# A change to a kernel

A Trainium2 kernel in raw Bass. Each change is traced through the code before it is run; then its result is given, and at the end why.

## The inputs

From the reference program:

~~~python
kernel_name = 'mk_adaln_d1_jaxref_r4_8d4f0b'
~~~

The reference program's inputs, by name, type and shape:

~~~text
L0_attn_x: float32 [8, 512, 256]
L0_attn_Wq: float32 [256, 256]
L0_attn_bq: float32 [256]
L0_attn_Wk: float32 [256, 256]
L0_attn_bk: float32 [256]
L0_attn_Wv: float32 [256, 256]
L0_attn_bv: float32 [256]
L0_attn_Wo: float32 [256, 256]
L0_attn_bo: float32 [256]
L0_ffn_weight: float32 [256, 256]
L0_ffn_bias: float32 [256]
L0_c: float32 [8, 256]
L0_wmod: float32 [256, 1536]
~~~

## The kernel

This version passes the check below. Parts that the changes do not touch are left out, as marked.

~~~python
from contextlib import ExitStack
import concourse.bass as bass
from concourse import mybir
ALU = mybir.AluOpType
ACT = mybir.ActivationFunctionType
F32 = mybir.dt.float32
F32R = mybir.dt.float32r
BF16 = mybir.dt.bfloat16
F8 = mybir.dt.float8e4
AX_X = mybir.AxisListType.X
P = 128
HEADS = 16
LN_EPS = 1e-5
BLOCK = 32
FP6_MAX = 7.5
MX_EPS = 1e-30
TO_E4M3 = 64.0
TIE_DOWN = -(2.0 ** -21) / TO_E4M3
def adaln_block(nc, x, wq, bq, wk, bk, wv, bv, wo, bo, wf, bf, cond, wmod, out):
    B, L, D = x.shape
    NT = L // P
    NC = D // P
    DH = D // HEADS
    HC = HEADS // NC
    INV_SCALE = 1.0 / float(DH) ** 0.5
    NB = D // BLOCK
    MODS = wmod.shape[1] // D
    assert P % DH == 0 and L == 512 and D == 256
    OFFS = [0]
    while 2 * max(OFFS[-1], 1) < L or OFFS[-1] == 0:
        OFFS.append(max(1, 2 * OFFS[-1]))
    NO = len(OFFS)
    assert NO == 10
# ... lines 34 to 39 stand in the diff
    NADD = NO - 1
    LAST_POOL = [3, 4, 5]
# ... lines 42 to 44 left out
    NSPLIT = 3
    NX1 = 3
# ... lines 47 to 50 left out
    with ExitStack() as ctx:
        def sb(name, shape, dt=F32):
            return ctx.enter_context(nc.sbuf_tensor(name, shape, dt))
        def sem(name):
            return ctx.enter_context(nc.semaphore(name))
        ps01, ps23, ps45, ps67 = (ctx.enter_context(nc.psum_tensor(f"ps{i}", [P, 2, 512], F32)) for i in range(4))
        ident = sb("ident", [P, P])
# ... lines 58 to 61 left out
        ones3 = sb("ones3", [NSPLIT, L], BF16)
        w_raw = sb("w_raw", [P, 5, NC, D])
        wT = sb("wT", [P, 5, NC, D])
        bias_rows = sb("bias_rows", [3 * NC, P])
        bias_cols = sb("bias_cols", [P, 3 * NC])
# ... lines 67 to 71 left out
        pv_buf = sb("pv_buf", [P, RING + NRING, NT, D])
# ... lines 73 to 75 left out
        bias_att = sb("bias_att", [NSPLIT, D], BF16)
        bias_ffn = sb("bias_ffn", [NSPLIT, D], BF16)
# ... lines 78 to 84 left out
        dump = sb("dump", [P, NT, D])
# ... lines 86 to 92 left out
        v_mean = sb("v_mean", [P, NC])
        attnT = w_raw[:, 0:2, :, :].rearrange("p a c k -> p (a c k)").rearrange("p (c l) -> p c l", l=L)
        sum1, negmean1, sq1, var1, rstd1, shift1 = (sb(nm, [P, NT]) for nm in
                                                    ("sum1", "negmean1", "sq1", "var1", "rstd1", "shift1"))
        sum2, negmean2, sq2, var2, rstd2, shift2 = (sb(nm, [P, NT]) for nm in
# ... lines 98 to 100 left out
        prod = sb("prod", [P, NO, NC, L])
        score_buf = sb("score_buf", [P, 2 * L])
        s_sb, s2_sb = score_buf[:, 0:L], score_buf[:, L:2 * L]
        d = score_buf[:, 0:NT * NS * HEADS].rearrange("p (t s h) -> p t s h", s=NS, h=HEADS)
# ... lines 105 to 111 stand in the diff
        scores = ps67[:, :, :].rearrange("p k (t c) -> p (k t) c", c=TCOL)[:, :, 0:NS * HEADS].rearrange(
            "p t (s h) -> p t s h", h=HEADS)
        wo_g = sb("wo_g", [P, NC, D])
        wf_g = sb("wf_g", [P, NC, D])
        x_res = sb("x_res", [P, NT, D])
        x1 = sb("x1", [P, NX1, NT, D])
# ... lines 118 to 123 stand in the diff
        xdT = w_raw[:, 2:4, :, :].rearrange("p a c k -> p (a c k)").rearrange("p (c l) -> p c l", l=L)
        outb = sb("outb", [P, NT, D])
        cond_sb, cond_e, cond_r, silu = (h2[0:B, i, :] for i in range(NT))
        brow = zq[0:B, 0:2 * D].rearrange("b (i c) -> b i c", c=D)
        sgn, mag = outb[0:B, 0:2, :], outb[0:B, 2:4, :]
# ... lines 129 to 134 stand in the diff
        s_spill = sem("modulation_spilled")
        s_const = sem("constants_made")
        s_cset = sem("setup_dve_step")
        s_aset = sem("setup_act_step")
        s_pset = sem("setup_pe_step")
        s_wTe = sem("weights_transposed")
# ... lines 141 to 148 left out
        s_xres = sem("x_res_loaded")
        s_out = sem("out_stored")
# ... lines 151 to 154 left out
        s_ln2 = sem("layer_norm2_act_step")
        s_ln2d = sem("layer_norm2_dve_step")
        s_var2 = sem("layer_norm2_variance_ready")
        s_rs2 = sem("layer_norm2_pool_step")
# ... lines 159 to 166 stand in the diff
        s_hcen = sem("centred_h_ready")
        s_vp = sem("v_in_psum")
# ... lines 169 to 172 left out
        s_prod = sem("qk_products_ready")
# ... lines 174 to 179 left out
        s_d = sem("scores_less_max")
        s_e = sem("exps_ready")
        s_w = sem("weights_normalised")
# ... lines 183 to 186 left out
        s_vm = sem("v_mean_ready")
        s_attp = sem("attention_in_psum")
# ... lines 189 to 194 stand in the diff
        s_x1n = sem("x1_norm_ready")
        s_mod = sem("x1_norm_scaled")
        s_h2 = sem("h2_ready")
        s_z = sem("zq_ready")
        s_q8 = sem("q8_ready")
# ... lines 200 to 214 stand in the diff
        TAIL = LAST - 3
        def has(i):
            return 0 <= i < B
        def upto(i):
            return min(max(i, 0), B)
        def by_token(ps):
            return ps[:, :, :].rearrange("p k (t c) -> p (k t) c", c=D)
        def over(small, n):
            return small.unsqueeze(2).broadcast_to([small.shape[0], small.shape[1], n])
# ... lines 224 to 240 left out
        def _(sp):
# ... lines 242 to 275 left out
            def load_row_ga(b):
                if b > 0:
                    sp.wait_ge(s_wog, b)
# ... lines 279 to 292 stand in the diff
                sp.dma_start(tokens(v_dram.ap()[b % 2, P:]), v_base[:, b % 2, :, :]).then_inc(s_vout, 16)
                sp.wait_ge(s_vout, 16 * b + 16)
            def shift_v(b, n):
                i = SHIFTED.index(n)
                if b > 0:
                    sp.wait_ge(s_pv, NO * (b - 1) + n + 1)
                first = P - OFFS[n]
                sp.dma_start(v_shift[:, i, :, :],
                             tokens(v_dram.ap()[b % 2, first:first + L])).then_inc(s_shift[i], 16)
            def store(b):
                sp.wait_ge(s_outb, 2 * b + 2)
                sp.dma_start(tokens(out[b]), outb[:, :, :]).then_inc(s_out, 16)
            def store_last(half_):
                sp.wait_ge(s_outb, 2 * LAST + half_ + 1)
# ... lines 307 to 375 left out
        def _(pool):
# ... lines 377 to 402 left out
            nc.gpsimd.tensor_tensor(fold[:, :].rearrange("p (i h) -> p i h", h=HEADS), first, second,
                                    ALU.add).then_inc(s_const, 1)
            def split_gated_biases():
                pool.wait_ge(s_cset, SETUP_ROWS)
                nc.gpsimd.tensor_copy(split8[:, 0], gated8[:, :, :]).then_inc(s_split, 1)
                pool.wait_ge(s_split, 1)
                nc.gpsimd.tensor_tensor(rest8[:, :, :], gated8[:, :, :], split8[:, 0], ALU.subtract).then_inc(s_split, 1)
# ... lines 410 to 412 left out
                nc.gpsimd.tensor_tensor(rest8[:, :, :], rest8[:, :, :], split8[:, 1], ALU.subtract).then_inc(s_split, 1)
                pool.wait_ge(s_split, 4)
                nc.gpsimd.tensor_copy(split8[:, 2], rest8[:, :, :]).then_inc(s_split, 1)
            def gate_projection(b):
                pool.wait_ge(s_rowga, 16 * b + 16)
# ... lines 418 to 424 stand in the diff
                pool.wait_ge(s_rowgb, 16 * b + 16)
                if b == 0:
                    pool.wait_ge(s_wTe, 5)
                else:
                    pool.wait_ge(s_ffp, 2 * b)
                nc.gpsimd.tensor_tensor(wf_g[:, :, :], wT[:, 4, :, :],
                                        row_gb[:, :, :].broadcast_to([P, NC, D]), ALU.mult).then_inc(s_wfg, 1)
            def rstd_before(b):
# ... lines 433 to 436 left out
                pool.wait_ge(s_rs1, NRS1 * b + 1)
                nc.gpsimd.tensor_tensor(shift1[:, :], negmean1[:, :], rstd1[:, :], ALU.mult).then_inc(s_rs1, 1)
# ... lines 439 to 443 left out
            def add(b, n):
                t = tiles_of(n)
                pool.wait_ge(s_pv, NO * b + n + 1)
                if n > 1:
                    pool.wait_ge(s_add, NADD * b + n - 1)
                dst = pv_buf[:, b % 2, t:NT, :]
                nc.gpsimd.tensor_tensor(dst, dst, ring(b, n)[:, t:NT, :], ALU.add).then_inc(s_add, 1)
            def add_last(n):
                pool.wait_ge(s_pv, NO * LAST + n + 1)
# ... lines 453 to 455 left out
                nc.gpsimd.tensor_tensor(dst, dst, ring(LAST, n), ALU.add).then_inc(s_add, 1)
            for b in STEPS:
# ... lines 458 to 461 left out
                if has(b - 3):
                    gate_ffn(b - 3)
                if has(b):
                    add(b, 1)
# ... lines 466 to 477 stand in the diff
                    add(b, 7)
                    add(b, 8)
                    add(b, 9)
# ... lines 481 to 493 left out
        def _(pe):
# ... lines 495 to 507 left out
            def weight_transposes(i):
# ... lines 509 to 516 left out
                for k in range(NC):
                    for c in range(NC):
                        mm = nc.tensor.transpose(ps[:, k, P * c:P * c + P], w_raw[:, i, c, P * k:P * k + P],
                                                 ident[:, :])
                mm.then_inc(s_pset, 1)
            weight_transposes(1)
            weight_transposes(0)
            pe.wait_ge(s_cset, 5)
            for j in range(2 * NC):
                mm = nc.tensor.transpose(ps23[:, 1, B * j:B * j + B], mod[:, j // NC, P * (j % NC):P * (j % NC) + P],
                                         ident[0:B, 0:B])
            pe.wait_ge(s_small, 48)
            mm = nc.tensor.transpose(ps23[:, 1, 64:64 + 3 * NC], bias_rows[:, :], ident[0:3 * NC, 0:3 * NC])
            mm.then_inc(s_pset, 1)
            def other_modulation():
                pe.wait_ge(s_wmod[1], 16)
                pe.wait_ge(s_wTe, 2)
# ... lines 534 to 539 stand in the diff
                if b == 0:
                    pe.wait_ge(s_cset, SETUP_COLS)
                else:
                    pe.wait_ge(s_v, NC * b - c)
                for t in range(NT):
                    mm = nc.tensor.transpose(ps23[:, c, P * t:P * t + P], x_norm[:, t, P * c:P * c + P], ident[:, :])
                mm.then_inc(s_hTp, 1)
            def k_rows(b, j):
                if j == 1:
                    pe.wait_ge(s_hT, NC * (b + 1))
                    if b == 0:
                        pe.wait_ge(s_wTe, 1)
                    if b == 1:
                        pe.wait_ge(s_s, 2)
                for k in range(NC):
                    mm = nc.tensor.matmul(ps23[:, j, :], wT[:, 1, k, P * j:P * j + P], hT[:, k, :],
                                          start=(k == 0), stop=(k == NC - 1))
                mm.then_inc(s_kp, 1)
# ... lines 558 to 571 stand in the diff
                    pe.wait_ge(s_wTe, 3)
                    pe.wait_ge(s_k, NC)
# ... lines 574 to 576 left out
                for k2 in (1, 0):
                    for t in (2 * k2, 2 * k2 + 1):
                        col = TILE[t][1]
                        for k in range(NC):
                            mm = nc.tensor.matmul(ps23[:, k2, col:col + D], h_cen[:, k, P * t:P * t + P],
# ... lines 582 to 601 stand in the diff
                else:
# ... lines 603 to 610 stand in the diff
                if which == 0:
                    if b == 0:
                        pe.wait_ge(s_const, CONST_ALL)
# ... lines 614 to 617 left out
                if which < 2:
                    for c in range(NC):
                        for g, n in enumerate(SETS[which]):
                            mm = nc.tensor.matmul(ps23[32 * g:32 * g + 32, 1, :], sel_sum[:, which, c, :],
                                                  prod[:, n, c, :], start=(c == 0 and which == 0),
                                                  stop=(c == NC - 1 and which == 1), skip_group_check=True)
                else:
# ... lines 625 to 629 left out
                    for c in range(NC):
                        for i, n in enumerate(SETS[which]):
                            g = 2 * c + i
                            mm = nc.tensor.matmul(ps23[32 * g:32 * g + 32, 0, :], sel_sum[:, 0, c, :],
                                                  prod[:, n, c, :], start=True, stop=True, skip_group_check=True)
                if which:
# ... lines 636 to 651 stand in the diff
                for t in range(NT):
                    col = TCOL * (t % 2) + P
                    mm = nc.tensor.matmul(ps67[:, t // 2, col:col + 2 * HEADS], s2_sb[:, P * t:P * t + P], fold[:, :],
                                          start=True, stop=True, skip_group_check=True)
# ... lines 656 to 677 stand in the diff
                    pe.wait_ge(s_prod, NO * B)
                    pe.wait_ge(s_xdT, b)
                for t in range(NT):
                    for c in range(NC):
                        mm = nc.tensor.transpose(ps[:, c, P * t:P * t + P], xd[:, t, P * c:P * c + P], ident[:, :])
                mm.then_inc(s_xdTp, 1)
            def ffn(b, half_):
                ps = ps67 if b < TAIL else ps23
# ... lines 686 to 704 stand in the diff
                if pre:
# ... lines 706 to 727 stand in the diff
                    weight_transposes(4)
                if pre:
                    head_sums(b + 1, 0)
                if post:
                    ffn(b - 3, 0)
                    ffn(b - 3, 1)
# ... lines 734 to 745 stand in the diff
            ffn(LAST - 3, 1)
            v_means(LAST)
            xd_transposes(LAST - 2)
# ... lines 749 to 759 left out
        def _(act):
# ... lines 761 to 774 left out
            def sums_before(b):
# ... lines 776 to 778 left out
                ins.then_inc(s_ln1, 1)
            def squares_before(b):
                act.wait_ge(s_ln1, NLN1 * (b - 1) + 1)
                act.wait_ge(s_rs1, NRS1 * b)
                nc.scalar.activation(negmean1[:, :], sum1[:, :], ACT.Copy, scale=-1.0 / D).then_inc(s_ln1, 1)
                act.wait_ge(s_ln1, NLN1 * (b - 1) + 2)
                for t in range(NT):
                    ins = nc.scalar.activation(dump[:, t, :], x_in[:, t, :], ACT.Square, bias=negmean1[:, t:t + 1],
                                               accum_out=sq1[:, t:t + 1])
                ins.then_inc(s_ln1, 1)
                act.wait_ge(s_ln1, NLN1 * (b - 1) + 3)
                nc.scalar.activation(var1[:, :], sq1[:, :], ACT.Copy, scale=1.0 / D, bias=LN_EPS).then_inc(s_var1, 1)
            def norm_before(b):
                act.wait_ge(s_rs1, NRS1 * (b + 1))
# ... lines 793 to 815 stand in the diff
                if b > 0:
                    act.wait_ge(s_h2, b)
                norm(x1[:, b % NX1], x1_norm, rstd2, shift2, s_x1n)
            def h_modulated(b, c):
                act.wait_ge(s_hTp, NC * (b + 1) - c)
                if b == 0:
                    act.wait_ge(s_cset, SETUP_COLS)
# ... lines 823 to 828 left out
                nc.scalar.activation(hT[:, c, :], ps23[:, c, :], ACT.Identity, scale=mod_cols[:, NC + c:NC + c + 1],
                                     bias=mod_cols[:, c:c + 1],
                                     accum_out=h_sum[:, b % 4, c:c + 1]).then_inc(s_hT, 1)
            def centre_h(b):
# ... lines 833 to 836 left out
                nc.scalar.activation(h_off[:, :], h_sum[:, b % 4, :], ACT.Copy, scale=-1.0 / L).then_inc(s_hoff, 1)
                act.wait_ge(s_hoff, b + 1)
# ... lines 839 to 849 stand in the diff
                    act.wait_ge(s_prod, NO * (b - 1))
                nc.scalar.activation(kT[:, b % 2, j, :], ps23[:, j, :], ACT.Identity,
                                     bias=bias_cols[:, j:j + 1]).then_inc(s_k, 1)
            def evacuate_v(b):
                if b > 1:
                    act.wait_ge(s_pv, NO * (b - 1))
                for i, k2 in enumerate((1, 0)):
                    act.wait_ge(s_vp, NC * b + i + 1)
                    nc.scalar.activation(v_base[:, b % 2, 2 * k2:2 * k2 + 2, :],
                                         ps23[:, k2, :].rearrange("p (t c) -> p t c", c=D), ACT.Copy).then_inc(s_v, 1)
# ... lines 860 to 878 stand in the diff
                    act.wait_ge(s_ffp, 2 * b)
                ps = ps67 if b < TAIL else ps01
# ... lines 881 to 886 stand in the diff
                if b > 0:
                    act.wait_ge(s_xd, b)
                nc.scalar.activation(q8[:, :], zq[:, :], ACT.Identity, bias=tie[:, 0:1],
                                     saturate=False).then_inc(s_q8, 1)
# ... lines 891 to 900 stand in the diff
            h_modulated(0, 1)
            h_modulated(0, 0)
# ... lines 903 to 909 stand in the diff
            norm_before(1)
# ... lines 911 to 915 left out
            squares_before(2)
            evacuate_weight(3)
            for b in range(-1, LAST):
                main, ahead, norm1 = has(b), has(b + 2) and b >= 0, has(b + 3) and b >= 0
                if has(b - 3):
# ... lines 921 to 971 stand in the diff
            evacuate_xd(LAST - 2)
            mean_of_v(LAST)
# ... lines 974 to 980 left out
        def _(dve):
            def chain(s, per, b):
                k = [0]
                def link(ins):
                    k[0] += 1
                    ins.then_inc(s, 1)
                    dve.wait_ge(s, per * b + k[0])
                return link, k
            def variance(src, negmean, var, step, done):
# ... lines 990 to 1000 left out
                nc.vector.tensor_tensor(var[:, :], var[:, :], diff2[:, :], ALU.add).then_inc(done, 1)
                assert k[0] == NLN2D
            link, k = chain(s_cset, 0, 0)
# ... lines 1004 to 1011 left out
            link(nc.vector.tensor_copy(mod_flat[:, 0:2 * D], ps45[0:B, 0, :]))
            link(nc.vector.tensor_scalar(mod[:, 1, :], mod[:, 1, :], 1.0, None, ALU.add))
            dve.wait_ge(s_pset, 5)
# ... lines 1015 to 1020 stand in the diff
                dve.wait_ge(s_pset, 7)
                link(nc.vector.tensor_copy(mod_flat[:, 2 * D:], ps67[0:B, :, :].rearrange("b k n -> b (k n)")))
                assert k[0] == SETUP_MOD
                for i, m in enumerate((2, 5)):
                    nc.vector.tensor_scalar(sgn[:, i, :], mod[:, m, :], 0.0, 2.0, ALU.is_ge, ALU.mult)
# ... lines 1026 to 1035 left out
            def setup_ffn_weight():
                link, k = chain(s_cset, 0, 0)
                k[0] = SETUP_ROWS
                dve.wait_ge(s_w_in[4], 16)
                dve.wait_ge(s_const, 3)
# ... lines 1041 to 1045 left out
                link(nc.vector.reciprocal(wf_inv[:, :], wf_scale[:, :]))
                link(nc.vector.tensor_tensor(wf_b, wf_b, over(wf_inv[:, :], BLOCK), ALU.mult))
                link(nc.vector.tensor_scalar(wf_q[:, :], w_raw[:, 4, :, :].rearrange("p c k -> p (c k)"), TIE_DOWN,
                                             None, ALU.add, saturate=False))
                link(nc.vector.tensor_tensor(wf_b, wf_qb, over(wf_scale[:, :], BLOCK), ALU.mult))
# ... lines 1051 to 1057 stand in the diff
                o = OFFS[n]
# ... lines 1059 to 1065 stand in the diff
                link, k = chain(s_post, NPOST, b)
# ... lines 1067 to 1075 stand in the diff
                if b > 0:
                    dve.wait_ge(s_xdTp, b)
                nc.vector.tensor_tensor(zq[:, :].rearrange("p (g k) -> p g k", k=BLOCK),
                                        h2[:, :, :].rearrange("p t (g k) -> p (t g) k", k=BLOCK),
                                        over(mx_inv, BLOCK), ALU.mult).then_inc(s_z, 1)
            def dequantise(b):
# ... lines 1082 to 1095 stand in the diff
                dve.wait_ge(s_T, b + 1)
                if b == 0:
                    dve.wait_ge(s_wTe, 4)
                else:
                    dve.wait_ge(s_pv, NO * b)
# ... lines 1101 to 1124 stand in the diff
                if n == 0:
                    dve.wait_ge(s_w, b + 1)
# ... lines 1127 to 1162 left out
            def merge_last():
# ... lines 1164 to 1166 left out
                nc.vector.tensor_tensor(dst, dst, pv_buf[:, 1 - LAST % 2], ALU.add).then_inc(s_addl, 1)
            for b in STEPS:
                main, pre = has(b), has(b + 1)
                def qk(*ns):
                    if pre:
                        for n in ns:
                            qk_product(b + 1, n)
                def pv(n):
                    if main:
# ... lines 1176 to 1187 stand in the diff
                pv(2)
                qk(1)
                pv(3)
                qk(2)
                qk(3)
                if has(b - 2):
# ... lines 1194 to 1212 stand in the diff
                if has(b - 2):
                    quantise(b - 2)
# ... lines 1215 to 1222 stand in the diff
            pv_product(LAST, 3)
            add_last(1)
            pv_product(LAST, 4)
# ... lines 1226 to 1232 stand in the diff
            dequantise(LAST - 2)
            add_last(7)
            result(LAST - 3, 0)
# ... lines 1236 to 1244 left out
            dve.wait_ge(s_x1, B)
# ... lines 1246 to 1274 left out
~~~

## The check

Each version is built for the chip and then run in the instruction-level simulator with its race detector on. The run must end, and the outputs must be finite and agree with the reference within bounds. A version can fail by a data race, a semaphore race, a deadlock, NaN or inf, wrong values, a read of memory that it has not written, or a refusal by the build. The simulator fills memory that was never written with NaN and refuses most reads of bytes that still belong to an earlier tile.

## Change 1, to the kernel above

~~~diff
--- before.py
+++ after.py
@@ -34,6 +34,7 @@
     SLOT = [2 * (n % 4) + n // 4 for n in range(8)] + [8, 9]
     NS = 10
     TCOL = L // 2
+    VM = L - NC
     SETS = [[0, 1, 2, 3], [4, 5, 6, 7], [8, 9]]
     SHIFTED = [n for n in range(NO) if 0 < OFFS[n] < P]
     RING, NRING = 2, 4
@@ -105,7 +106,7 @@
         by_t = ps45[:, :, :].rearrange("p k (t c) -> p (k t) c", c=TCOL)
         w = by_t[:, :, 0:NS * HEADS].rearrange("p t (s h) -> p t s h", h=HEADS)
         mx, z_sum = (by_t[:, :, (NS + i) * HEADS:(NS + i + 1) * HEADS] for i in range(2))
-        amax, mx_inv, mx_scale = (by_t[:, i, (NS + 2) * HEADS:(NS + 2) * HEADS + NT * NB] for i in range(3))
+        amax, mx_inv = (by_t[:, i, (NS + 2) * HEADS:(NS + 2) * HEADS + NT * NB] for i in range(2))
         mx0 = sb("mx0", [P, NT, HEADS])
         em = sb("em", [P, NT, HEADS])
         z_inv = sb("z_inv", [P, NT, HEADS])
@@ -118,6 +119,7 @@
         rows8 = x1[0:B, NX1 - 1, :, :]
         x1_norm = sb("x1_norm", [P, NT, D])
         h2 = sb("h2", [P, NT, D])
+        mx_scale = sb("mx_scale", [P, NT * NB])
         zq = sb("zq", [P, NT * D])
         q8 = sb("q8", [P, NT * D], F8)
         xd = zq[:, :].rearrange("p (t c) -> p t c", c=D)
@@ -129,6 +131,8 @@
         gated8, rest8 = h2[0:B, 0:2, :], h2[0:B, 2:4, :]
         s_cond = sem("condition_loaded")
         s_small = sem("small_loaded")
+        s_qopen = sem("q_banks_opened")
+        s_qseed = sem("q_bias_in_psum")
         s_brow = sem("bias_rows_loaded")
         s_w_in = [sem(f"{nm}_loaded") for nm in ("wq", "wk", "wv", "wo", "wf")]
         s_wmod = [sem(f"wmod_{nm}_loaded") for nm in ("columns", "rows")]
@@ -159,8 +163,7 @@
         s_xnorm = sem("x_norm_ready")
         s_hTp = sem("hT_in_psum")
         s_hT = sem("hT_ready")
-        s_qp = sem("q_in_psum")
-        s_q = sem("q_ready")
+        s_q = sem("q_in_psum")
         s_kp = sem("k_in_psum")
         s_k = sem("k_ready")
         s_hoff = sem("h_mean_ready")
@@ -189,6 +192,7 @@
         s_att = sem("attention_ready")
         s_wog = sem("wo_gated")
         s_wfg = sem("wf_gated")
+        s_yseed = sem("x_in_projection_banks")
         s_yp = sem("y_in_psum")
         s_x1 = sem("x1_ready")
         s_post = sem("post_dve_step")
@@ -200,15 +204,16 @@
         s_xd = sem("xd_ready")
         s_xdTp = sem("xdT_in_psum")
         s_xdT = sem("xdT_ready")
+        s_fseed = sem("x1_in_ffn_banks")
         s_ffp = sem("ffn_in_psum")
         s_outb = sem("out_ready")
         CONST_SUM = 6 + 4 * NC
         CONST_ALL = CONST_SUM + NO + 1
         SETUP_COLS, SETUP_MOD, SETUP_ROWS, SETUP_WF = 6, 7, 14, 20
         NGATED = 5
-        NLN1, NRS1, NLN2, NLN2D, NRS2 = 3, 2, 3, 3, 2
+        NLN1, NRS1, NLN2, NLN2D, NRS2 = 3, 2, 2, 3, 2
         NPOST = 3
-        NSM = 6
+        NSM = 5
         TILE = [(t // 2, (t % 2) * D) for t in range(NT)]
         LAST = B - 1
         STEPS = range(-3, LAST)
@@ -279,14 +284,14 @@
                 sp.dma_start(row_ga[:, :, :], rows_dram.ap()[b, GA:GA + 1].partition_broadcast(P)).then_inc(s_rowga, 16)
             def load_bias_att(b):
                 if b > 0:
-                    sp.wait_ge(s_yp, b)
+                    sp.wait_ge(s_yp, 2 * b)
                 sp.dma_start(bias_att[:, :], bias_dram.ap()[b, :, 0]).then_inc(s_batt, 16)
             def load_bias_ffn(b):
                 if b > 0:
                     sp.wait_ge(s_ffp, 2 * b)
                 sp.dma_start(bias_ffn[:, :], bias_dram.ap()[b, :, 1]).then_inc(s_bffn, 16)
             def load_x_res(b):
-                sp.wait_ge(s_x1, b)
+                sp.wait_ge(s_yseed, 2 * b)
                 sp.dma_start(x_res[:, :, :], tokens(x[b])).then_inc(s_xres, 16)
             def spill_v(b):
                 sp.wait_ge(s_v, NC * (b + 1))
@@ -418,7 +423,7 @@
                 if b == 0:
                     pool.wait_ge(s_wTe, 4)
                 else:
-                    pool.wait_ge(s_yp, b)
+                    pool.wait_ge(s_yp, 2 * b)
                 nc.gpsimd.tensor_tensor(wo_g[:, :, :], wT[:, 3, :, :],
                                         row_ga[:, :, :].broadcast_to([P, NC, D]), ALU.mult).then_inc(s_wog, 1)
             def gate_ffn(b):
@@ -466,12 +471,12 @@
                     add(b, 2)
                     add(b, 3)
                     add(b, 4)
+                if has(b):
+                    gate_projection(b)
+                    add(b, 5)
+                    add(b, 6)
                 if has(b + 3):
                     rstd_before(b + 3)
-                if has(b):
-                    add(b, 5)
-                    gate_projection(b)
-                    add(b, 6)
                 if has(b - 1):
                     rstd_after(b - 1)
                 if has(b):
@@ -534,6 +539,11 @@
                 modulation(ps67[0:B, 0, :], 1)
                 modulation(ps67[0:B, 1, :], 2).then_inc(s_pset, 1)
             weight_transposes(2)
+            pe.wait_ge(s_wTe, 2)
+            pe.wait_ge(s_const, 6)
+            for j in range(NC):
+                mm = nc.tensor.matmul(ps01[:, j, :], ones3[:, 0:P], ones3[:, :], start=True, stop=True)
+            mm.then_inc(s_qopen, 1)
             def h_transposes(b, c):
                 if c == 1:
                     pe.wait_ge(s_xnorm, b + 1)
@@ -558,14 +568,13 @@
             def q_rows(b):
                 if b == 0:
                     pe.wait_ge(s_wTe, 2)
-                else:
-                    pe.wait_ge(s_prod, NO * b)
                 pe.wait_ge(s_hT, NC * (b + 1))
                 for j in range(NC):
+                    pe.wait_ge(s_qseed, NC * b + j + 1)
                     for k in range(NC):
                         mm = nc.tensor.matmul(ps01[:, j, :], wT[:, 0, k, P * j:P * j + P], hT[:, k, :],
-                                              start=(k == 0), stop=(k == NC - 1))
-                    mm.then_inc(s_qp, 1)
+                                              start=False, stop=(k == NC - 1), skip_group_check=True)
+                mm.then_inc(s_q, 1)
             def v_rows(b):
                 pe.wait_ge(s_hcen, b + 1)
                 if b == 0:
@@ -582,20 +591,31 @@
                                                   wT[:, 2, k, :], start=(t % 2 == 0 and k == 0),
                                                   stop=(t % 2 == 1 and k == NC - 1), skip_group_check=True)
                     mm.then_inc(s_vp, 1)
+            def x_free(b):
+                if b == 0:
+                    pe.wait_ge(s_cset, SETUP_MOD)
+                else:
+                    pe.wait_ge(s_d, b)
+                if b == 2:
+                    pe.wait_ge(s_wTe, 5)
+                if has(b - 2):
+                    pe.wait_ge(s_x1, b - 1)
+                if has(b - 4):
+                    pe.wait_ge(s_outb, 2 * (b - 3))
             def v_means(b):
                 pe.wait_ge(s_hT, NC * (b + 1))
                 if b == LAST:
                     pe.wait_ge(s_x1, LAST)
                 else:
-                    pe.wait_ge(s_d, 2 * b + 4)
+                    x_free(b + 1)
                 for c in range(NC):
                     for k in range(NC):
-                        mm = nc.tensor.matmul(ps67[:, 0, c:c + 1], wT[:, 2, k, P * c:P * c + P],
+                        mm = nc.tensor.matmul(ps67[:, 1, VM + c:VM + c + 1], wT[:, 2, k, P * c:P * c + P],
                                               h_sum[:, b % 4, k:k + 1], start=(k == 0), stop=(k == NC - 1))
                 mm.then_inc(s_vmp, 1)
             def attention_transposes(b):
                 pe.wait_ge(s_vm, b + 1)
-                if has(b - 2) and b < LAST - 1:
+                if has(b - 2) and b + 1 < LAST:
                     pe.wait_ge(s_xdT, b - 1)
                 if b == LAST:
                     pe.wait_ge(s_addl, len(LAST_DVE) + 1)
@@ -603,8 +623,9 @@
                     pe.wait_ge(s_add, NADD * (b + 1))
                 for t in range(NT):
                     for c in range(NC):
-                        mm = nc.tensor.transpose(ps67[:, c, P * t:P * t + P], pv_buf[:, b % 2, t, P * c:P * c + P],
-                                                 ident[:, :])
+                        mm = nc.tensor.matmul(ps67[:, c, P * t:P * t + P], pv_buf[:, b % 2, t, P * c:P * c + P],
+                                              ident[:, :], start=(t == 0), stop=(t == NT - 1), is_transpose=True,
+                                              skip_group_check=True)
                 mm.then_inc(s_attp, 1)
             def head_sums(b, which):
                 pe.wait_ge(s_prod, NO * b + max(SETS[which]) + 1)
@@ -636,16 +657,7 @@
                     mm.then_inc(s_sp, 1)
             def scores_by_token(b):
                 pe.wait_ge(s_s, 2 * b + 2)
-                if b == 0:
-                    pe.wait_ge(s_cset, SETUP_MOD)
-                else:
-                    pe.wait_ge(s_d, 2 * b)
-                if b == 2:
-                    pe.wait_ge(s_wTe, 5)
-                if has(b - 2):
-                    pe.wait_ge(s_x1, b - 1)
-                if has(b - 4):
-                    pe.wait_ge(s_outb, 2 * (b - 3))
+                x_free(b)
                 for t in range(NT):
                     col = TCOL * (t % 2)
                     nc.tensor.transpose(ps67[:, t // 2, col:col + P], s_sb[:, P * t:P * t + P], ident[:, :])
@@ -656,22 +668,27 @@
                 mm.then_inc(s_T, 1)
             def project(b):
                 pe.wait_ge(s_batt, 16 * b + 16)
-                pe.wait_ge(s_att, b + 1)
+                pe.wait_ge(s_att, NC * (b + 1))
                 for k2 in range(2):
+                    if b < LAST:
+                        pe.wait_ge(s_yseed, 2 * b + k2 + 1)
                     nc.tensor.matmul(ps67[:, k2, :].rearrange("p (t c) -> p t c", c=D), ones3[:, 0:P],
-                                     bias_att[:, :].unsqueeze(1).broadcast_to([NSPLIT, 2, D]), start=True, stop=False)
-                pe.wait_ge(s_wog, b + 1)
-                for t in range(NT):
-                    k2, col = TILE[t]
-                    for k in range(NC):
-                        mm = nc.tensor.matmul(ps67[:, k2, col:col + D], attnT[:, k, P * t:P * t + P],
-                                              wo_g[:, k, :], start=False, stop=(t % 2 == 1 and k == NC - 1))
-                mm.then_inc(s_yp, 1)
+                                     bias_att[:, :].unsqueeze(1).broadcast_to([NSPLIT, 2, D]), start=(b == LAST),
+                                     stop=False, skip_group_check=True)
+                    if k2 == 0:
+                        pe.wait_ge(s_wog, b + 1)
+                    for t in (2 * k2, 2 * k2 + 1):
+                        col = TILE[t][1]
+                        for k in range(NC):
+                            mm = nc.tensor.matmul(ps67[:, k2, col:col + D], attnT[:, k, P * t:P * t + P],
+                                                  wo_g[:, k, :], start=False, stop=(t % 2 == 1 and k == NC - 1),
+                                                  skip_group_check=True)
+                    mm.then_inc(s_yp, 1)
             def xd_transposes(b):
                 pe.wait_ge(s_xd, b + 1)
                 if b < TAIL:
                     ps = ps67
-                    pe.wait_ge(s_d, 2 * b + 8)
+                    pe.wait_ge(s_d, b + 4)
                     pe.wait_ge(s_vm, b + 3)
                 else:
                     ps = ps01
@@ -686,19 +703,20 @@
                 if half_ == 0:
                     pe.wait_ge(s_bffn, 16 * b + 16)
                     pe.wait_ge(s_xdT, b + 1)
-                    if b < TAIL:
-                        pe.wait_ge(s_x1, b + 3)
-                    else:
+                    if b >= TAIL:
                         pe.wait_ge(s_s, 2 * B)
                         pe.wait_ge(s_outb, 2 * b)
+                if b < TAIL:
+                    pe.wait_ge(s_fseed, 2 * b + half_ + 1)
                 nc.tensor.matmul(ps[:, half_, :].rearrange("p (t c) -> p t c", c=D), ones3[:, 0:P],
-                                 bias_ffn[:, :].unsqueeze(1).broadcast_to([NSPLIT, 2, D]), start=True, stop=False)
+                                 bias_ffn[:, :].unsqueeze(1).broadcast_to([NSPLIT, 2, D]), start=(b >= TAIL), stop=False,
+                                 skip_group_check=True)
                 pe.wait_ge(s_wfg, b + 1)
                 for t in (2 * half_, 2 * half_ + 1):
                     col = TILE[t][1]
                     for k in range(NC):
                         mm = nc.tensor.matmul(ps[:, half_, col:col + D], xdT[:, k, P * t:P * t + P], wf_g[:, k, :],
-                                              start=False, stop=(t % 2 == 1 and k == NC - 1))
+                                              start=False, stop=(t % 2 == 1 and k == NC - 1), skip_group_check=True)
                 mm.then_inc(s_ffp, 1)
             for b in STEPS:
                 main, pre, ahead, post = has(b), has(b + 1), has(b + 2), has(b - 3)
@@ -706,22 +724,20 @@
                     q_rows(b + 1)
                 if b == -1:
                     other_modulation()
+                if post:
+                    xd_transposes(b - 3)
                 if pre:
                     v_rows(b + 1)
                 if has(b - 1):
-                    v_means(b - 1)
-                if post:
-                    xd_transposes(b - 3)
+                    attention_transposes(b - 1)
                 if ahead:
                     h_transposes(b + 2, 1)
                     h_transposes(b + 2, 0)
                 if has(b - 1):
-                    attention_transposes(b - 1)
+                    project(b - 1)
                 if ahead and b != -1:
                     k_rows(b + 2, 1)
                     k_rows(b + 2, 0)
-                if has(b - 1):
-                    project(b - 1)
                 if b == -1:
                     weight_transposes(3)
                 if b == 1:
@@ -734,12 +750,14 @@
                 if pre:
                     head_sums(b + 1, 1)
                     head_sums(b + 1, 2)
+                if main:
+                    v_means(b)
+                if pre:
                     scores_by_token(b + 1)
                 if b == -1:
                     k_rows(1, 1)
                     k_rows(1, 0)
             xd_transposes(LAST - 3)
-            v_means(LAST - 1)
             attention_transposes(LAST - 1)
             project(LAST - 1)
             ffn(LAST - 3, 0)
@@ -793,23 +811,26 @@
                 if b > 0:
                     act.wait_ge(s_hTp, b)
                 norm(x_in, x_norm, rstd1, shift1, s_xnorm)
-            def sums_after(b):
+            def take_x1(b):
+                if b >= NX1:
+                    act.wait_ge(s_outb, 2 * (b - NX1 + 1))
+                for t in range(NT):
+                    if t % 2 == 0:
+                        act.wait_ge(s_yp, 2 * b + t // 2 + 1)
+                    ins = nc.scalar.activation(x1[:, b % NX1, t, :], by_token(ps67)[:, t, :], ACT.Identity,
+                                               accum_out=sum2[:, t:t + 1])
+                ins.then_inc(s_x1, 1)
+            def squares_after(b):
                 act.wait_ge(s_x1, b + 1)
-                for t in range(NT):
-                    ins = nc.scalar.activation(dump[:, t, :], x1[:, b % NX1, t, :], ACT.Identity,
-                                               accum_out=sum2[:, t:t + 1])
-                ins.then_inc(s_ln2, 1)
-            def squares_after(b):
-                act.wait_ge(s_ln2, NLN2 * b + 1)
                 if b > 0:
                     act.wait_ge(s_rs2, NRS2 * b)
                 nc.scalar.activation(negmean2[:, :], sum2[:, :], ACT.Copy, scale=-1.0 / D).then_inc(s_ln2, 1)
-                act.wait_ge(s_ln2, NLN2 * b + 2)
+                act.wait_ge(s_ln2, NLN2 * b + 1)
                 for t in range(NT):
                     ins = nc.scalar.activation(dump[:, t, :], x1[:, b % NX1, t, :], ACT.Square,
                                                bias=negmean2[:, t:t + 1], accum_out=sq2[:, t:t + 1])
                 ins.then_inc(s_ln2, 1)
-                act.wait_ge(s_ln2, NLN2 * b + 3)
+                act.wait_ge(s_ln2, NLN2 * b + 2)
                 nc.scalar.activation(var2[:, :], sq2[:, :], ACT.Copy, scale=1.0 / D, bias=LN_EPS).then_inc(s_var2, 1)
             def norm_after(b):
                 act.wait_ge(s_rs2, NRS2 * (b + 1))
@@ -839,11 +860,11 @@
                 for c in range(NC):
                     ins = nc.scalar.activation(h_cen[:, c, :], hT[:, c, :], ACT.Identity, bias=h_off[:, c:c + 1])
                 ins.then_inc(s_hcen, 1)
-            def add_q_bias(b):
+            def seed_q(b):
+                act.wait_ge(s_prod, NO * b)
                 for j in range(NC):
-                    act.wait_ge(s_qp, NC * b + j + 1)
-                    nc.scalar.activation(ps01[:, j, :], ps01[:, j, :], ACT.Identity,
-                                         bias=bias_cols[:, 2 * NC + j:2 * NC + j + 1]).then_inc(s_q, 1)
+                    nc.scalar.activation(ps01[:, j, :], bias_cols[:, 2 * NC + j:2 * NC + j + 1].broadcast_to([P, L]),
+                                         ACT.Copy).then_inc(s_qseed, 1)
             def evacuate_k(b, j):
                 act.wait_ge(s_kp, NC * (b + 1) - j)
                 if b > 1:
@@ -860,19 +881,25 @@
             def mean_of_v(b):
                 act.wait_ge(s_vmp, b + 1)
                 if b > 0:
-                    act.wait_ge(s_att, b)
+                    act.wait_ge(s_att, NC * b)
                 for c in range(NC):
-                    ins = nc.scalar.activation(v_mean[:, c:c + 1], ps67[:, 0, c:c + 1], ACT.Identity, scale=1.0 / L,
-                                               bias=bias_cols[:, NC + c:NC + c + 1])
+                    ins = nc.scalar.activation(v_mean[:, c:c + 1], ps67[:, 1, VM + c:VM + c + 1], ACT.Identity,
+                                               scale=1.0 / L, bias=bias_cols[:, NC + c:NC + c + 1])
                 ins.then_inc(s_vm, 1)
             def evacuate_attention(b):
                 act.wait_ge(s_vm, b + 1)
                 act.wait_ge(s_attp, b + 1)
                 if b > 0:
-                    act.wait_ge(s_yp, b)
+                    act.wait_ge(s_yp, 2 * b)
                 for c in range(NC):
-                    ins = nc.scalar.activation(attnT[:, c, :], ps67[:, c, :], ACT.Identity, bias=v_mean[:, c:c + 1])
-                ins.then_inc(s_att, 1)
+                    nc.scalar.activation(attnT[:, c, :], ps67[:, c, :], ACT.Identity,
+                                         bias=v_mean[:, c:c + 1]).then_inc(s_att, 1)
+            def seed_projection(b):
+                act.wait_ge(s_xres, 16 * b + 16)
+                for k2 in range(2):
+                    act.wait_ge(s_att, NC * b + k2 + 1)
+                    nc.scalar.activation(ps67[:, k2, :].rearrange("p (t c) -> p t c", c=D),
+                                         x_res[:, 2 * k2:2 * k2 + 2, :], ACT.Copy).then_inc(s_yseed, 1)
             def evacuate_xd(b):
                 act.wait_ge(s_xdTp, b + 1)
                 if b > 0:
@@ -881,6 +908,17 @@
                 for c in range(NC):
                     ins = nc.scalar.activation(xdT[:, c, :], ps[:, c, :], ACT.Copy)
                 ins.then_inc(s_xdT, 1)
+            def seed_ffn(b):
+                act.wait_ge(s_x1, b + 3)
+                for k2 in range(2):
+                    nc.scalar.activation(ps67[:, k2, :].rearrange("p (t c) -> p t c", c=D),
+                                         x1[:, b % NX1, 2 * k2:2 * k2 + 2, :], ACT.Copy).then_inc(s_fseed, 1)
+            def take_result(b, half_):
+                act.wait_ge(s_ffp, 2 * b + half_ + 1)
+                if b > 0 and half_ == 0:
+                    act.wait_ge(s_out, 16 * b)
+                nc.scalar.activation(outb[:, 2 * half_:2 * half_ + 2, :],
+                                     ps67[:, half_, :].rearrange("p (t c) -> p t c", c=D), ACT.Copy).then_inc(s_outb, 1)
             def quantised(b):
                 act.wait_ge(s_const, 3)
                 act.wait_ge(s_z, b + 1)
@@ -891,10 +929,8 @@
             def exps(b):
                 act.wait_ge(s_max, b + 1)
                 nc.scalar.activation(em[:, :, :], mx0[:, :, :], ACT.Exp, scale=-INV_SCALE).then_inc(s_em, 1)
-                for k2 in range(2):
-                    t = slice(2 * k2, 2 * k2 + 2)
-                    act.wait_ge(s_d, 2 * b + k2 + 1)
-                    nc.scalar.activation(w[:, t], d[:, t], ACT.Exp, scale=INV_SCALE).then_inc(s_e, 1)
+                act.wait_ge(s_d, b + 1)
+                nc.scalar.activation(w, d[:, :, :, :], ACT.Exp, scale=INV_SCALE).then_inc(s_e, 1)
             norm_before(0)
             evacuate_weight(1)
             evacuate_weight(0)
@@ -903,7 +939,6 @@
             evacuate_weight(2)
             evacuate_k(0, 1)
             evacuate_k(0, 0)
-            add_q_bias(0)
             centre_h(0)
             sums_before(1)
             squares_before(1)
@@ -921,51 +956,60 @@
                     quantised(b - 3)
                 if main:
                     exps(b)
+                if has(b - 1):
+                    mean_of_v(b - 1)
                 if b == 0:
                     evacuate_k(1, 1)
                     evacuate_k(1, 0)
-                if main:
-                    add_q_bias(b + 1)
                 if ahead:
                     norm_before(b + 2)
+                if has(b - 3):
+                    evacuate_xd(b - 3)
                 if main:
                     evacuate_v(b + 1)
                 if has(b - 1):
-                    mean_of_v(b - 1)
-                if has(b - 3):
-                    evacuate_xd(b - 3)
-                if has(b - 1):
                     evacuate_attention(b - 1)
+                    seed_projection(b - 1)
                 if ahead:
                     h_modulated(b + 2, 1)
                     h_modulated(b + 2, 0)
                 if norm1:
                     sums_before(b + 3)
-                    squares_before(b + 3)
+                if has(b - 1):
+                    take_x1(b - 1)
                 if ahead:
                     evacuate_k(b + 2, 1)
                     evacuate_k(b + 2, 0)
+                if has(b - 3):
+                    seed_ffn(b - 3)
+                if ahead:
                     centre_h(b + 2)
-                if has(b - 1):
-                    sums_after(b - 1)
+                if norm1:
+                    squares_before(b + 3)
                 if b == 1:
                     evacuate_weight(4)
                 if has(b - 1):
                     squares_after(b - 1)
+                if has(b - 3):
+                    take_result(b - 3, 0)
+                    take_result(b - 3, 1)
                 act.wait_ge(s_sp, 2 * (b + 1) + 1)
                 if b >= 0:
                     act.wait_ge(s_T, b + 1)
                 nc.scalar.activation(s_sb[:, :], ps23[:, 1, :], ACT.Copy).then_inc(s_s, 1)
                 act.wait_ge(s_sp, 2 * (b + 1) + 2)
                 nc.scalar.activation(s2_sb[:, :], ps23[:, 0, :], ACT.Copy).then_inc(s_s, 1)
+                if has(b + 2):
+                    seed_q(b + 2)
                 if has(b - 1):
                     norm_after(b - 1)
             quantised(LAST - 3)
             exps(LAST)
+            mean_of_v(LAST - 1)
             evacuate_xd(LAST - 3)
-            mean_of_v(LAST - 1)
             evacuate_attention(LAST - 1)
-            sums_after(LAST - 1)
+            seed_projection(LAST - 1)
+            take_x1(LAST - 1)
             squares_after(LAST - 1)
             quantised(LAST - 2)
             norm_after(LAST - 1)
@@ -1015,6 +1059,10 @@
             nc.vector.tensor_copy(bias_cols[:, :], ps23[:, 1, 64:64 + 3 * NC])
             link(nc.vector.tensor_copy(cols8[:, :, :], ps23[:, 1, 0:2 * NC * B].rearrange("p (j b) -> p b j", b=B)))
             assert k[0] == SETUP_COLS
+            dve.wait_ge(s_qopen, 1)
+            for j in range(NC):
+                nc.vector.tensor_copy(ps01[:, j, :],
+                                      bias_cols[:, 2 * NC + j:2 * NC + j + 1].broadcast_to([P, L])).then_inc(s_qseed, 1)
             def setup_rows():
                 link, k = chain(s_cset, 0, 0)
                 k[0] = SETUP_COLS
@@ -1051,7 +1099,7 @@
                 assert k[0] == SETUP_WF
             def qk_product(b, n):
                 if n == 0:
-                    dve.wait_ge(s_q, NC * (b + 1))
+                    dve.wait_ge(s_q, b + 1)
                     dve.wait_ge(s_k, NC * (b + 1))
                     if b > 0:
                         dve.wait_ge(s_sp, 2 * b)
@@ -1059,7 +1107,7 @@
                 nc.vector.tensor_tensor(prod[:, n, :, o:L], ps01[:, :, o:L], kT[:, b % 2, :, 0:L - o],
                                         ALU.mult).then_inc(s_prod, 1)
             def residual(b):
-                dve.wait_ge(s_yp, b + 1)
+                dve.wait_ge(s_yp, 2 * b + 2)
                 dve.wait_ge(s_xres, 16 * b + 16)
                 nc.vector.tensor_tensor(x1[:, b % NX1], by_token(ps67), x_res[:, :, :], ALU.add).then_inc(s_x1, 1)
             def block_maxima(b):
@@ -1067,9 +1115,9 @@
                 dve.wait_ge(s_h2, b + 1)
                 link(nc.vector.tensor_reduce(amax, h2[:, :, :].rearrange("p t (g k) -> p (t g) k", k=BLOCK), AX_X,
                                              ALU.max, apply_absolute_value=True))
-                link(nc.vector.tensor_scalar(mx_scale, amax, TO_E4M3 / FP6_MAX, TO_E4M3 * MX_EPS,
+                link(nc.vector.tensor_scalar(mx_scale[:, :], amax, TO_E4M3 / FP6_MAX, TO_E4M3 * MX_EPS,
                                              ALU.mult, ALU.max))
-                nc.vector.reciprocal(mx_inv, mx_scale).then_inc(s_post, 1)
+                nc.vector.reciprocal(mx_inv, mx_scale[:, :]).then_inc(s_post, 1)
                 assert k[0] == NPOST - 1
             def quantise(b):
                 dve.wait_ge(s_post, NPOST * b + NPOST)
@@ -1082,14 +1130,13 @@
                 dve.wait_ge(s_q8, b + 1)
                 nc.vector.tensor_tensor(xd[:, :, :].rearrange("p t (g k) -> p (t g) k", k=BLOCK),
                                         q8[:, :].rearrange("p (g k) -> p g k", k=BLOCK),
-                                        over(mx_scale, BLOCK), ALU.mult).then_inc(s_xd, 1)
+                                        over(mx_scale[:, :], BLOCK), ALU.mult).then_inc(s_xd, 1)
             def result(b, half_):
                 dve.wait_ge(s_ffp, 2 * b + half_ + 1)
                 if b > 0 and half_ == 0:
                     dve.wait_ge(s_out, 16 * b)
                 t = slice(2 * half_, 2 * half_ + 2)
-                ps = ps67 if b < TAIL else ps23
-                nc.vector.tensor_tensor(outb[:, t, :], ps[:, half_, :].rearrange("p (t c) -> p t c", c=D),
+                nc.vector.tensor_tensor(outb[:, t, :], ps23[:, half_, :].rearrange("p (t c) -> p t c", c=D),
                                         x1[:, b % NX1, t, :], ALU.add).then_inc(s_outb, 1)
             def softmax_max(b):
                 link, k = chain(s_sm, NSM, b)
@@ -1101,24 +1148,20 @@
                 link(nc.vector.tensor_reduce(mx, scores.rearrange("p t s h -> p t h s"), AX_X, ALU.max))
                 nc.vector.tensor_scalar(mx0[:, :, :], mx, 0.0, None, ALU.max).then_inc(s_max, 1)
                 dve.wait_ge(s_max, b + 1)
-                for k2 in range(2):
-                    t = slice(2 * k2, 2 * k2 + 2)
-                    nc.vector.tensor_tensor(d[:, t], scores[:, t], per_head(mx0[:, t], NS), ALU.subtract).then_inc(s_d, 1)
+                nc.vector.tensor_tensor(d[:, :, :, :], scores, per_head(mx0, NS), ALU.subtract).then_inc(s_d, 1)
             def per_head(v, n):
-                return v.unsqueeze(2).broadcast_to([P, v.shape[1], n, HEADS])
+                return v[:, :, :].unsqueeze(2).broadcast_to([P, NT, n, HEADS])
             def softmax_weights(b):
                 link, k = chain(s_sm, NSM, b)
                 k[0] = 1
                 dve.wait_ge(s_em, b + 1)
-                for k2 in range(2):
-                    t = slice(2 * k2, 2 * k2 + 2)
-                    dve.wait_ge(s_e, 2 * b + k2 + 1)
-                    link(nc.vector.tensor_tensor(w[:, t], w[:, t], per_head(em[:, t], NS), ALU.subtract))
+                dve.wait_ge(s_e, b + 1)
+                link(nc.vector.tensor_tensor(w, w, per_head(em, NS), ALU.subtract))
                 link(nc.vector.tensor_reduce(z_sum, w.rearrange("p t s h -> p t h s"), AX_X, ALU.add))
                 link(nc.vector.scalar_tensor_tensor(out=z_sum, in0=em[:, :, :], scalar=float(L), in1=z_sum,
                                                     op0=ALU.mult, op1=ALU.add))
                 link(nc.vector.reciprocal(z_inv[:, :, :], z_sum))
-                nc.vector.tensor_tensor(w, w, per_head(z_inv[:, :, :], NS), ALU.mult).then_inc(s_w, 1)
+                nc.vector.tensor_tensor(w, w, per_head(z_inv, NS), ALU.mult).then_inc(s_w, 1)
                 assert k[0] == NSM
             def pv_product(b, n):
                 t = tiles_of(n)
@@ -1176,12 +1219,12 @@
                         pv_product(b, n)
                 if main:
                     softmax_max(b)
+                if has(b - 3):
+                    dequantise(b - 3)
                 if b == 1:
                     setup_ffn_weight()
                 if main:
                     softmax_weights(b)
-                if has(b - 3):
-                    dequantise(b - 3)
                 pv(0)
                 pv(1)
                 qk(0)
@@ -1194,19 +1237,13 @@
                     block_maxima(b - 2)
                 pv(4)
                 qk(4)
-                if has(b - 1):
-                    residual(b - 1)
                 qk(5)
                 pv(5)
                 qk(6)
                 qk(7)
                 pv(6)
-                if has(b - 3):
-                    result(b - 3, 0)
                 qk(8)
                 qk(9)
-                if has(b - 3):
-                    result(b - 3, 1)
                 pv(7)
                 pv(8)
                 pv(9)
@@ -1215,8 +1252,8 @@
                 if b == -1:
                     setup_rows()
             softmax_max(LAST)
+            dequantise(LAST - 3)
             softmax_weights(LAST)
-            dequantise(LAST - 3)
             pv_product(LAST, 0)
             pv_product(LAST, 1)
             pv_product(LAST, 2)
@@ -1226,7 +1263,6 @@
             block_maxima(LAST - 2)
             quantise(LAST - 2)
             pv_product(LAST, 5)
-            residual(LAST - 1)
             pv_product(LAST, 6)
             add_last(6)
             pv_product(LAST, 7)
~~~

### Trace

1. Hunks in order.
 - Constants: `VM = L - NC` = 510. `mx_scale` moves from ps45 to SBUF, 128 B per partition.
 - Semaphores: `s_qopen`, `s_qseed`, `s_yseed`, `s_fseed` added; `s_qp` removed; `s_q` is now one per batch. NLN2 = 2, NSM = 5.
 - SP and Pool: `s_yp` thresholds doubled; `load_x_res` waits on `s_yseed`; `gate_projection` moves before add 5 and `rstd_before` after add 6.
 - PE: ps01 is opened; `q_rows` uses start=False; `v_means` writes ps67 bank 1, columns 510-511; attention transposes carry one start per bank; `project` and `ffn` accumulate on seeds; loop order changes.
 - ACT: `take_x1`, `seed_q`, `seed_projection`, `seed_ffn`, `take_result`; one exp instead of two; new order.
 - DVE: seeds q(0); unsplit softmax; `dequantise` moved earlier; `residual` and `result` remain only in the tail.

2. Are the written bits set in ps01 when q accumulates? The opener writes all 512 columns × 128 partitions of both banks with start=True. The Trainium skill's PSUM page says VectorE and ScalarE writes leave those bits alone, and a matmul without first_mm adds where the bit is set. So bias + q results. The later printed PE writers of ps01 are `q_rows` (start=False) and `xd_transposes` for b >= TAIL, which waits `s_prod, NO * B`. Bits persist for every batch.

3. Does the opener overwrite live data? It waits `s_wTe, 2`. The bank choice in `weight_transposes` is left out. The old `q_rows(0)` wrote ps01 behind that same wait, with weight 2's transposes already queued, consistent with weight 2 lying elsewhere. `ones3`'s writer is left out behind `s_const, 6`; the opened values are overwritten anyway.

4. `s_qseed` counts. DVE gives 1, 2; `q_rows(0)` waits 1, then 2. `seed_q(1)` in step -1 waits `s_prod` 10, after q(0) was consumed, then gives 3, 4; `q_rows(1)` waits 3, 4. `has(b + 2)` covers batches 1..LAST. The DVE and ACT increments are ordered through `s_prod`. PE may write bank 0 while ACT seeds bank 1: separate banks.
 bias_cols in DVE's seed: its copy precedes the cols8 copy, whose `link` waits; the VectorE queue is strict FIFO.

5. Removing `add_q_bias` drops ACT's wait for q before hT is overwritten. `h_modulated(b+2)` waits `s_hTp`, raised by transposes PE issues after `q_rows(b+1)`; matmuls complete in program order, so the q reads are done.

6. ps67 bits for `project`. Attention: t=0 starts banks 0 and 1; t=1..3 find clear bits and overwrite, setting them. All 512 columns end set, including 510-511 after `v_means`. ACT evacuates, waits `s_att, NC * b + k2 + 1`, seeds x and increments `s_yseed`. For b=0, PE waits `s_att` 2, then 1 and 2. The seeded sum is x + bias + projection. LAST uses start=True with `residual`, matching `start=(b == LAST)`.

7. Bits for `ffn`: would `xd_transposes`, with separate starts, leave them partial? In step b the order is xd(b-3), attention(b-1), project(b-1), ffn(b-3). Attention sets every bit in between, and project starts nothing. Each loop step from 3 to LAST-1 has this order, and b-3 <= LAST-4 < TAIL. Tail batches use ps23 with start=True. `weight_transposes(4)` in step 1 is followed by attention(1) in step 2.

8. ps67 ownership, step b=3. PE xd(0) waits `s_d` 4 and `s_vm` 3, after the scores and mean are read. Attention(2) waits `s_xdT` 1. `take_x1(2)` reads bank k2 after `s_yp` 5, then 6. `seed_ffn(0)` waits `s_x1` 3. ffn(0) waits `s_fseed` 1, 2; `take_result` waits `s_ffp` 1, 2. `v_means(3)` then calls `x_free(4)`: `s_d` 4, `s_x1` 3, `s_outb` 2, all of which precede it. Every handover is covered.
 First trip: `v_means(0)` waits `s_d` 1 in `x_free(1)`. Step 1: `x_free(2)` adds `s_wTe` 5, and weight 4's transposes were issued earlier in that PE step.

9. Do score writes destroy the v sums? Scores end at column 256 + 160 = 416 of each bank; 510-511 are untouched. Starts clear bits, not data. `mean_of_v(b-1)` follows `exps(b)`, which waits `s_d, b + 1`; DVE has then left ps67, so ACT and DVE do not collide on that bank. `v_means(LAST)` waits `s_x1, LAST`.

10. x1 ring of three: `take_x1(3)` overwrites slot 0 after `s_outb` 2, the results of batch 0; `seed_ffn(0)` has read it by then. sum2 is read by `negmean2` before ACT continues past `s_ln2`. NLN2 = 2 matches negmean and squares.

11. Early `dequantise` against exps in ps45: would DVE read a bank that ACT writes? It reads q8 and `mx_scale`, both SBUF now; that closes the collision. `block_maxima(b-2)` rewrites `mx_scale` after `dequantise(b-3)` on DVE. `mx_inv` stays in ps45, but `quantise` reads it before the next `softmax_max`, so before the next `s_d`.
 NSM: one link in max, then subtract, reduce, fused add, reciprocal = 5. The exp waits `s_d, b + 1` and weights wait `s_e, b + 1`.

12. `s_outb` comes from ACT up to LAST-4, then DVE. `result(LAST-3, 0)` waits `s_out, 16 * b`, and the preceding store waited for ACT's final increments. `s_x1` for LAST comes from DVE, whose `s_yp` wait follows PE's `v_means(LAST)` wait on LAST. No mixed increments.

13. Deadlock in step b: `gate_projection(b)` waits for project(b-1), which needs ACT's seed and the previous wo_g. ACT's seed needs exps, xd, v and attention; those need adds of b-1 and DVE work before pv, not Pool add(b,5). ACT's `squares_before(b+3)` precedes its `s_sp` wait, so Pool's `rstd_before` is served. `seed_q` needs q·k products that DVE finishes after pv(6); of Pool's adds of batch b, DVE has by then waited only for add(b,1) and add(b,2), which Pool issues before `gate_projection(b)`. DVE's wait on `s_qopen` needs only weight evacuations and constants.
 `load_x_res(b)` waits `s_yseed, 2 * b`, supplied one step earlier. The SP loop order is left out.

14. Operands: ACT and DVE access PSUM as fp32; `tensor_tensor` on w has one PSUM input with em in SBUF. The reciprocal reads SBUF and writes PSUM. The broadcast seed is a read with step 0. Matmul outputs stay within one bank.

15. No fault follows from the printed lines. The riskiest new access is ffn's start=False accumulation on x1 after xd transposes; attention's `start=(t == 0)` over both banks closes it. Residual risk lies in the hidden SP order and `weight_transposes`. The forecast is a pass.

Verdict before the run: it passes the check (chance of passing: 80 in 100).

### Result

The version passed the check. It also gave the right result on a Trainium2 chip.

## Why change 1 passed

A near version failed with a data race:

~~~text
PsumBankConflict: PSUM bank conflict (core 0): Activation READ(ps3) and the earlier PE WRITE(ps3) both use PSUM bank 6, partitions 0-31, and nothing orders them: the earlier instruction is PE instruction #326 and engine Activation is only synchronized with PE instructions through #315.
Prior Instruction I-1202 :  PE Matmult out=[dt.float32@ps3_set+128:[[1024, 128], [1, 128]]] in=[dt.float32@ident_set:[[128, 128], [1, 128]], dt.float32@pv_buf_set+256:[[6144, 128], [1, 128]]] start_tensor_calc=False stop_tensor_calc=False is_transpose=True tile_size=(128, 128) tile_position=(0, 0) 
[cut]
~~~

From that version to this one:

~~~diff
--- before.py
+++ after.py
@@ -616,4 +616,6 @@
             def attention_transposes(b):
                 pe.wait_ge(s_vm, b + 1)
+                if has(b - 2) and b + 1 < LAST:
+                    pe.wait_ge(s_xdT, b - 1)
                 if b == LAST:
                     pe.wait_ge(s_addl, len(LAST_DVE) + 1)
~~~

The weak point is the handover of `ps67` from xd to attention. In step b, PE issues `xd_transposes(b - 3)` and then `attention_transposes(b - 1)`, both into `ps67`. ACT copies the first result out in `evacuate_xd`.

The wait `s_vm, b + 1` does not cover that copy, because ACT runs `mean_of_v(b - 1)` before `evacuate_xd(b - 3)`. The adds wait does not name ACT's copy either. Only `pe.wait_ge(s_xdT, b - 1)` does: it is met when the copy of batch b - 2 has ended.

The near version lacks exactly this wait. Its message names an Activation read and a PE write in bank 6. The PE write is a transpose from `pv_buf_set+256` to `ps3_set+128`, which is t = 1, c = 0 of an even batch, and ACT is synchronized with PE only through #315, before #326. The read is likely `evacuate_xd(0)` against attention of batch 2; the message does not print it.

The rule is in the message and in the Trainium skill's PSUM page: two engines must not access one bank and quadrant at once. Afterwards ACT's evacuation, `s_att`, `s_yseed`, `s_yp` and `s_fseed` carry `ps67` onward, and attention's `start=(t == 0)` leaves every written bit set for the seeded sums.

The trace in hindsight. The forecast was right. Step 8 decided it: "Attention(2) waits `s_xdT` 1" is the wait whose removal made the near version fail, though the step did not ask why `s_vm` is insufficient. Steps 6 and 7 correctly close the accumulation bits.

Step 13 is false in "needs only weight evacuations and constants": PE also waits `s_cset, 5` and `s_small, 48` before the opener. DVE has reached 6 there, so no cycle follows.

Steps 3 and 13 leaned on left-out lines, namely the bank choice in `weight_transposes` and the SP order. The pass settles both doubts for the checked run.

To carry over. When a change moves a PSUM evacuation or reorders PE work on shared banks, find for each new PE write the semaphore raised by the previous reader itself, by later compute of its engine, or behind a wait for that reader or an explicit drain of its engine. A semaphore that the same engine raises earlier in its queue does not show that the later read has ended.
